# A change to a kernel

A Trainium2 kernel in raw Bass. Each change is traced through the code before it is run; then its result is given, and at the end why.

## The inputs

The reference program's inputs, by name, type and shape:

~~~text
x: float32 [64, 64, 256]
ctx_512: float32 [64, 64, 64]
L0_attn_Wq: float32 [16, 256, 16]
L0_attn_bq: float32 [16, 16]
L0_attn_Wk: float32 [4, 256, 16]
L0_attn_bk: float32 [4, 16]
L0_attn_Wv: float32 [4, 256, 16]
L0_attn_bv: float32 [4, 16]
L0_xattn_Wc: float32 [256, 256]
L0_xattn_bc: float32 [256]
L0_ffn_gate_weight: float32 [64, 256]
L0_ffn_Wg: float32 [64, 176, 256]
L0_ffn_Wu: float32 [64, 176, 256]
L0_ffn_Wd: float32 [64, 256, 176]
L0_ffn_Sg: float32 [352, 256]
L0_ffn_Su: float32 [352, 256]
L0_ffn_Sd: float32 [256, 352]
~~~

## The kernel

This version passes the check below. Parts that the changes do not touch are left out, as marked.

~~~python
import concourse.bass as bass
from concourse import mybir
from contextlib import ExitStack
F32 = mybir.dt.float32
BF16 = mybir.dt.bfloat16
I32 = mybir.dt.int32
U32 = mybir.dt.uint32
ALU = mybir.AluOpType
ACT = mybir.ActivationFunctionType
AX = mybir.AxisListType
B, S, E = 64, 64, 256
H, G, D = 16, 4, 16
NT = B * S // 128
GT = 4
NG = NT // GT
# ... lines 16 to 21 left out
FIRST, LAST = -12, 2 * NT + 10
# ... lines 23 to 27 left out
NE, M = 64, 176
# ... lines 29 to 35 left out
NB = NT * 128 // BT // 2
# ... lines 37 to 74 left out
def key_rows(g):
    h = (g - NG) // (NG // 2)
    return slice(NE * h, NE * (h + 1))
def weight_rows(g):
    h = 1 - (g - NG) // (NG // 2)
    return slice(NE * h, NE * (h + 1))
def half_blocks(g):
    i = (g - NG) % (NG // 2)
    return slice(GBL * i, GBL * (i + 1))
def half_cols(g):
    i = (g - NG) % (NG // 2)
    return slice(TOK * i, TOK * (i + 1))
# ... lines 87 to 90 left out
def crossed(m):
    return NT <= m < 2 * NT
def routed(g):
    return NG <= g < 2 * NG
def ring_uses():
    uses = []
    for m in range(FIRST, LAST):
        if crossed(m - 2):
            uses.append((("OT", m - 2), "act"))
        if 0 <= m < 2 * NT:
# ... lines 101 to 132 left out
GE = 5
MC = [(0, 128), (128, 128), (256, MS - 256)]
AT = {2 * NT + k: (k,) for k in range(8)} | {2 * NT + 8: (8, 9)}
SAVED = 6
SOON = SAVED + 4
def attention_phase(nc, ctx, mem, w):
# ... lines 139 to 212 left out
    with nc.Block() as block:
        @block.sync
        def _(sp):
# ... lines 216 to 243 left out
            rows = w["rows"][0:NT * 128, :].rearrange("(g t p) e -> g p t e", p=128, t=GT)
# ... lines 245 to 253 left out
            for g in range(2 * NG):
# ... lines 255 to 263 left out
                if g == 1:
                    late_inputs()
                    sp.dma_start(w["rows"][NT * 128:, :], zeros[0:CAP, 0:E + NE]).then_inc(s_zd, 16)
# ... lines 267 to 283 left out
        def _(pe):
# ... lines 285 to 324 left out
            def scores(m):
# ... lines 326 to 334 left out
                for c in range(2):
                    if not cross:
                        for r, b in ((0, 0), (1, 0), (0, 1), (1, 1)):
                            rows = slice(64 * r, 64 * (r + 1))
                            nc.tensor.matmul(Sc[m % 2][64 * b:64 * (b + 1), r, 256 * c:256 * (c + 1)],
                                             ident_bf[rows, rows], mask[rows, :], start=True, stop=False)
                    for r, b in ((0, 0), (1, 0), (0, 1), (1, 1)):
                        rows = slice(64 * r, 64 * (r + 1))
# ... lines 343 to 425 left out
            def shared_up(k):
                i, u = k // 6, k % 6
                (m0, n), half = MC[u // 2], u % 2
                if k == 0:
                    pe.wait_ge(s_shw, 48)
                    pe.wait_ge(s_sub, 2 * NT)
# ... lines 432 to 435 left out
                for c in range(2):
                    at = half * MS + m0
# ... lines 438 to 441 left out
            for m in range(FIRST, LAST):
                if 0 <= m - 1 < 2 * NT:
                    pv(m - 1)
                if 0 <= m + 1 < 2 * NT:
# ... lines 446 to 448 left out
                if 0 <= m < 2 * NT:
# ... lines 450 to 483 left out
        def _(act):
# ... lines 485 to 490 left out
            def xt(g, v):
# ... lines 492 to 494 left out
                cols = slice(256 * v, 256 * (v + 1))
                if is_cross(g):
                    if v == 0:
                        act.wait_ge(s_sc, 4 * (g - 1))
                    nc.scalar.activation(qT[:, g % 2, :, cols].rearrange("p c (t q) -> p c t q", t=2), src,
                                         ACT.Identity, scale=SCALE).then_inc(s_act, 1)
                else:
                    nc.scalar.copy(xhT[:, g % 2, :, cols].rearrange("p c (t q) -> p c t q", t=2), src).then_inc(s_act, 1)
            def keys(g):
# ... lines 504 to 510 left out
                if is_cross(g):
                    for t in (0, 1):
                        last = nc.scalar.copy(kT[:].rearrange("p (u t q) -> p u t q", u=2, t=2)[:, :, t, :],
# ... lines 514 to 528 left out
            def values(g):
# ... lines 530 to 535 left out
                for h in range(2):
                    rows = slice(64 * h, 64 * (h + 1))
                    last = nc.scalar.copy(vbd[rows, g % 2, :, :, h, 0:D],
                                          bank(name)[rows, :].rearrange("p (b g d) -> p b g d", g=G, d=D))
                last.then_inc(s_act, 1)
            def out_t(m):
                name = ("OT", m)
                act.wait_ge(s_fill, ring.filled(name))
                nc.scalar.copy(oT[:, m % 2].rearrange("p c q -> p (c q)"), bank(name)[:, 0:E]).then_inc(s_act, 1)
            def probs(m):
                if m >= 2:
                    act.wait_ge(s_pv, m - 1)
                for v in range(2):
                    name = (f"TP{v}", m)
                    act.wait_ge(s_fill, ring.filled(name))
                    nc.scalar.copy(ET[:, m % 2, 4 * v:4 * v + 4].rearrange("p j q -> p (j q)"),
# ... lines 552 to 563 left out
            def xn_t(g):
                for c in range(2):
                    name = (f"XN{c}", g)
                    act.wait_ge(s_fill, ring.filled(name))
                    nc.scalar.copy(xnT[:, c, TOK * (g - NG):TOK * (g - NG + 1)], bank(name)[:]).then_inc(s_act, 1)
            def logits(g):
# ... lines 570 to 573 left out
                nc.scalar.copy(logT[:], bank(name)[0:NE, :]).then_inc(s_act, 1)
# ... lines 575 to 577 left out
            def weights_t(g):
                name = ("WP", g)
                act.wait_ge(s_fill, ring.filled(name))
                nc.scalar.copy(mem["wt"][weight_rows(g), half_cols(g)], bank(name)[0:NE, :]).then_inc(s_wk, 1)
# ... lines 582 to 591 left out
            def shared_save(k):
                n, half = MC[k // 2][1], k % 2
                act.wait_ge(s_shu, k + 1)
                nc.scalar.copy(mem["su" if half else "sg"][0:n, k // 2, :], mem["banks"][(k + 2) % 4][0:n, :]).then_inc(s_shs, 1)
# ... lines 596 to 598 left out
            for m in range(FIRST, LAST):
                if crossed(m - 2):
                    out_t(m - 2)
                if 0 <= m < 2 * NT:
# ... lines 603 to 630 left out
                if 0 <= m + 1 < 2 * NT:
# ... lines 632 to 656 left out
        def _(dve):
# ... lines 658 to 686 left out
            def output(m):
# ... lines 688 to 693 left out
                nc.vector.tensor_tensor(att[:, m % 2, :].rearrange("p (h d) -> p h d", d=D), o[:, :, 0:D],
                                        rc[:, m % 2, :].unsqueeze(2).to_broadcast([128, H, D]),
                                        ALU.mult).then_inc(s_att, 1)
            def wc(m):
# ... lines 698 to 701 left out
                nc.vector.tensor_tensor(X[:, m - NT, :], bank(name)[:, 0:E], X[:, m - NT, :], ALU.add).then_inc(s_dve, 1)
            def route_stats(m):
                n = m - NT
                dve.wait_ge(s_dve, ring.saved(("WC", m))[1])
                nc.vector.bn_stats(rst[:, n % GT, :], X[:, n, :]).then_inc(s_rst, 1)
            def route_meanvar(m):
                n = m - NT
# ... lines 709 to 733 left out
            def groups_kept(g):
# ... lines 735 to 742 left out
                nc.vector.tensor_scalar(gm[:], gs2[:], 0.0, None, ALU.is_lt).then_inc(s_gm, 1)
            def experts(g):
# ... lines 745 to 757 left out
                nc.vector.tensor_scalar(wa[:, g % 2, :, key_rows(g)], tmp2[:], 0.0, None, ALU.is_lt).then_inc(s_te, 1)
            def keys(g):
# ... lines 760 to 762 left out
                nc.vector.scalar_tensor_tensor(out=blk, in0=packed, scalar=0.0, in1=desc[key_rows(g), half_blocks(g)],
                                               op0=ALU.is_gt, op1=ALU.mult).then_inc(s_blk, 1)
# ... lines 765 to 768 left out
            for m in range(FIRST, LAST):
# ... lines 770 to 773 left out
                if 0 <= m - 1 < 2 * NT:
                    recip(m - 1)
                    output(m - 1)
                if 0 <= m + 1 < 2 * NT:
# ... lines 778 to 804 left out
        def _(pool):
            def deviation(g):
# ... lines 807 to 814 left out
                nc.gpsimd.tensor_tensor(nmr[:, g % 2, :], mv[:, g % 2, :, 0], rstd[:, g % 2, :],
                                        ALU.mult).then_inc(s_pw, 1)
                pool.wait_ge(s_pw, 2 * g + 2)
                nc.gpsimd.tensor_scalar(nmr[:, g % 2, :], nmr[:, g % 2, :], -1.0, None, ALU.mult).then_inc(s_rs, 1)
            def route_deviation(g):
# ... lines 820 to 827 left out
                nc.gpsimd.tensor_tensor(rnmr[:, k, :], rmv[:, k, :, 0], rrstd[:, k, :], ALU.mult).then_inc(s_rpw, 1)
                pool.wait_ge(s_rpw, 2 * i + 2)
                nc.gpsimd.tensor_scalar(rnmr[:, k, :], rnmr[:, k, :], -1.0, None, ALU.mult).then_inc(s_rrs, 1)
            def keep(g):
                i = g - NG
                pool.wait_ge(s_gm, 5 * (i + 1))
                nc.gpsimd.tensor_tensor(tmp[:].rearrange("p t (g e) -> p (t g) e", e=NE // NGRP),
                                        lg[:].rearrange("p t (g e) -> p (t g) e", e=NE // NGRP),
                                        gm[:].unsqueeze(2).to_broadcast([128, GT * NGRP, NE // NGRP]),
                                        ALU.mult).then_inc(s_kept, 1)
                pool.wait_ge(s_kept, i + 1)
                nc.gpsimd.tensor_tensor(sc[:], tmp[:], r4[:].unsqueeze(2).to_broadcast([128, GT, NE]),
                                        ALU.mult).then_inc(s_scaled, 1)
            def weigh(g):
# ... lines 842 to 846 left out
                nc.gpsimd.tensor_tensor(wa[:, g % 2, :, weight_rows(g)], sc[:], wa[:, g % 2, :, key_rows(g)],
                                        ALU.mult).then_inc(s_wa, 1)
# ... lines 849 to 859 left out
            def values(g):
# ... lines 861 to 863 left out
                for h in range(2):
                    nc.gpsimd.tensor_scalar(vbd[:, g % 2, :, :, h, 0:D],
                                            w["ctx2"][:, i % 2].rearrange("p b (g d) -> p b g d", d=D),
                                            mem["halfmask"][:, h:h + 1], None, ALU.mult).then_inc(s_vb, 1)
# ... lines 868 to 887 left out
            for m in range(FIRST, LAST):
# ... lines 889 to 896 left out
                if m % 4 == 2 and is_cross((m + 6) // 4):
                    deviation((m + 6) // 4)
                if m % 4 == 1 and is_cross((m + 3) // 4):
                    bias((m + 3) // 4)
                if m % 4 == 1 and routed((m - 5) // 4):
                    route_deviation((m - 5) // 4)
                if m % 4 == 2 and is_cross((m + 2) // 4):
                    values((m + 2) // 4)
                if m % 4 == 3 and routed((m - 11) // 4):
                    keep((m - 11) // 4)
                if m % 4 == 0 and routed((m - 12) // 4):
                    weigh((m - 12) // 4)
                if 0 <= m - 1 < NT:
                    residual(m - 1)
def late_pieces():
    out = []
    for g in range(GE, NG):
        out += [("U", g, u) for u in range(6)] + [("D", g, t) for t in range(GT)]
    return out
def moe_phase(nc, ctx, mem, w):
    def sem(name):
        return ctx.enter_context(nc.semaphore(f"m_{name}"))
    X, ident, xnT, key, wt, kw, nz, tk, outs, top1, low, left, cand, off, bits, top2, both, thr, top, tokf, slot, mark, lastk, sg, su, hT, sh, tokens, targets = (
        mem[k] for k in ("X", "ident", "xnT", "keys", "wt", "kw", "nz", "tk", "outs", "top1", "low", "left", "cand", "off", "bits", "top2", "both", "thr", "top", "tokf", "slot",
                         "mark", "lastk", "sg", "su", "hT", "sh", "tokens", "targets"))
    xg, xT, sil, hid, wcol, own, lastone, lastrow = (
        mem[k] for k in ("xg", "xT", "sil", "hid", "wcol", "own", "lastone", "lastrow"))
    lastsb = mem["lastsb"]
    P = mem["banks"]
    sgu, sd, wgu, wd = mem["sgu"], mem["sd"], w["wgu_sb"], w["wd_sb"]
    s_w = w["s_w"]
    y0 = xnT[:].rearrange("p c n -> p (c n)").rearrange("p (g t e) -> p g t e", t=GT, e=E)
    wgu_words = wgu[:].rearrange("p j n -> p (j n)")
    y1 = [wgu_words[:, GT * E * g:GT * E * (g + 1)] for g in range(5)]
    y1 += [tk[:, GT * E * g:GT * E * (g + 1)] for g in range(2)]
    y1 = [y.rearrange("p (t e) -> p t e", e=E) for y in y1] + [sh]
    sums = [y[0:NT * 128, :].rearrange("(g t p) e -> g p t e", p=128, t=GT) for y in w["sums"]]
    out_rows = w["out"].rearrange("(g t p) e -> g p t e", p=128, t=GT)
    XP, GP, DP = P[0:2], P[2:4], P[4:6]
# ... lines 936 to 947 stand in the diff
    def ups(g, u):
        return 6 * g + u + 1 - SOON
    def silus(g, u):
        return u // 2 + 1 if g == 0 else 3 + 6 * (g - 1) + u + 1
    s_one = sem("columns")
    s_slot = sem("slots")
    s_up = sem("up")
    s_sil = sem("silu")
    s_hid = sem("hidden")
    s_dn = sem("down")
    s_sh = sem("down_saved")
    s_add = sem("added")
    s_top = sem("top")
    s_cut = sem("cut")
    s_merge = sem("halves_merged")
    s_mcut = sem("merge_cut")
    s_nz = sem("keys_or_none")
    s_top1 = sem("blocks_top")
    s_cut1 = sem("blocks_cut")
    s_unp = sem("unpacked")
    s_min = sem("last_block")
    s_bit = sem("last_bits")
    s_tk = sem("tokens_keys")
    s_thr = sem("threshold")
    s_tok = sem("token_step")
    s_tt = sem("tokens_t")
    s_list = sem("tokens_ready")
    s_over = sem("over")
    s_late = sem("late_filled")
    s_lsil = sem("late_silu")
    s_lhid = sem("late_hidden")
    s_ladd = sem("late_added")
    s_g = [sem(f"gathered{j}") for j in range(EB)]
    s_x = sem("rows_t")
    s_xe = sem("rows_t_saved")
    s_wc = sem("slot_weights")
    s_gu = sem("gate_up")
    s_esil = sem("expert_silu")
    s_h = sem("expert_hidden")
    s_d = sem("expert_down")
    s_o = sem("weighted")
    s_s = [sem(f"added{k}") for k in range(2)]
    s_l = [sem(f"last_stored{j}") for j in range(EB)]
    s_last = sem("lasts")
    s_y = [sem(f"sums_loaded{g}") for g in range(NG)]
    s_ov = sem("overflow_rows")
    s_xo = sem("overflow_added")
    s_sum = sem("sum")
    s_res = sem("result")
    s_out = sem("stored")
    def late_drained(k):
        kind, g, n = LATE[k]
        i = g - GE
        if kind == "D":
            return s_ladd, GT * i + n + 1
        return (s_lsil if n % 2 == 0 else s_lhid), 3 * i + n // 2 + 1
    with nc.Block() as block:
        @block.sync
        def _(sp):
            def store_last(e):
                sp.wait_ge(s_o, e + 1)
                sp.dma_start(w["lasts"][e:e + 1, :], outs[CAP - 1:CAP, e % EB, :]).then_inc(s_l[e % EB], 16)
            for j in range(EB):
                sp.dma_start(wgu[:, j, :], w["wgu"][j]).then_inc(s_w[j], 16)
                sp.dma_start(wd[:, j, :], w["wd"][j]).then_inc(s_w[j], 16)
            for e in range(NE):
                if e + EB < NE:
                    sp.wait_ge(s_gu, e + 1)
                    sp.dma_start(wgu[:, e % EB, :], w["wgu"][e + EB]).then_inc(s_w[e % EB], 16)
                    sp.wait_ge(s_d, e + 1)
                    sp.dma_start(wd[:, e % EB, :], w["wd"][e + EB]).then_inc(s_w[e % EB], 16)
                if e >= 1:
                    store_last(e - 1)
            store_last(NE - 1)
            for j in range(EB):
                sp.wait_ge(s_l[j], 16 * (NE // EB))
            for h in range(2):
# ... lines 1025 to 1031 stand in the diff
            for g in ORDER:
                if g == 3:
                    sp.wait_ge(s_late, UP7[-1] + 1)
                sp.dma_start(y0[:, g], sums[0][g]).then_inc(s_y[g], 16)
                sp.dma_start(y1[g], sums[1][g]).then_inc(s_y[g], 16)
        @block.tensor
        def _(pe):
            def up(g, u, out):
                c, k = u // 2, u % 2
                m0, m = MC[c]
                for e in range(2):
                    last = nc.tensor.matmul(out[0:m, :], sgu[:, e, k * MS + m0:k * MS + m0 + m],
                                            xnT[:, e, TOK * g:TOK * (g + 1)], start=e == 0, stop=e == 1)
                return last
            def overflow_rows(n, out, start):
                at = 128 * (n % (NT // 2))
                rows = weight_rows(NG + n // GT)
                return nc.tensor.matmul(out, wt[rows, at:at + 128], lastsb[rows, :], start=start, stop=True)
            def down(t, out, more=False):
                for c, (m0, m) in enumerate(MC):
                    last = nc.tensor.matmul(out, hT[0:m, c, 128 * t:128 * (t + 1)], sd[0:m, c, :],
                                            start=c == 0, stop=c == 2 and not more)
                return last
            def tokens_t():
                pe.wait_ge(s_sil, silus(GE - 1, 0))
                pe.wait_ge(s_tok, 7)
                nc.tensor.transpose(P[0][0:CAP, 0:NE], tokf[NE:128, :], ident[NE:128, NE:128]).then_inc(s_tt, 1)
            def early_up(g):
                for u in range(6):
                    if ups(g, u) <= 0:
                        continue
                    if g == GE - 1 and u == 5:
                        tokens_t()
# ... lines 1065 to 1077 stand in the diff
                if k < 2:
                    pe.wait_ge(s_sh, 2 * (GE - 1) + k + 1)
                else:
                    pe.wait_ge(*late_drained(k - 2))
                if kind == "U":
# ... lines 1083 to 1090 stand in the diff
                j = e % EB
                pe.wait_ge(s_g[j], 16 * (e // EB + 1))
                if e >= 2:
# ... lines 1094 to 1099 stand in the diff
                last.then_inc(s_x, 1)
            def gate_up(e):
                j = e % EB
                pe.wait_ge(s_w[j], 32 * (e // EB + 1))
                pe.wait_ge(s_xe, e + 1)
                if e >= 2:
                    pe.wait_ge(s_h, e - 1)
                for u in range(4):
                    for c in range(2):
                        last = nc.tensor.matmul(GP[e % 2][0:MH, CAP * u:CAP * (u + 1)],
                                                wgu[:, j, 4 * MH * c + MH * u:4 * MH * c + MH * (u + 1)],
                                                xT[:, e % 2, c, :], start=c == 0, stop=c == 1)
                last.then_inc(s_gu, 1)
            def expert_down(e):
                j = e % EB
                pe.wait_ge(s_h, e + 1)
                if e >= 2:
                    pe.wait_ge(s_o, e - 1)
                for u in range(2):
                    last = nc.tensor.matmul(DP[e % 2][0:CAP, 0:E], hid[:, e % 2, u, :],
                                            wd[:, j, E * u:E * (u + 1)], start=u == 0, stop=u == 1)
# ... lines 1121 to 1131 stand in the diff
                    rows_t(e)
                if 0 <= e - 1 < NE:
                    gate_up(e - 1)
                if e >= 2:
                    expert_down(e - 2)
            def overflow(b):
                if b >= 6:
                    pe.wait_ge(s_xo, b - 5)
# ... lines 1140 to 1158 stand in the diff
        @block.scalar
        def _(act):
            def gate(g):
                for c, (m0, m) in enumerate(MC):
                    if g == 0:
                        nc.scalar.activation(sg[0:m, c, :], sg[0:m, c, :], ACT.Silu).then_inc(s_sil, 1)
                        continue
                    if ups(g, 2 * c) > 0:
                        act.wait_ge(s_up, ups(g, 2 * c))
                    act.wait_ge(s_hid, 3 * (g - 1) + c + 1)
                    nc.scalar.activation(sg[0:m, c, :], P[2 * c][0:m, :], ACT.Silu).then_inc(s_sil, 1)
# ... lines 1170 to 1181 stand in the diff
                    c, m = n // 2, MC[n // 2][1]
                    act.wait_ge(s_late, k + 1)
                    if g == GE:
                        act.wait_ge(s_hid, 3 * GE)
                    else:
                        act.wait_ge(s_lhid, 3 * (g - GE - 1) + c + 1)
                    nc.scalar.activation(sg[0:m, c, :], P[6 + k % 2][0:m, :], ACT.Silu).then_inc(s_lsil, 1)
            def save(e):
                act.wait_ge(s_x, e + 1)
                if e >= 2:
                    act.wait_ge(s_gu, e - 1)
                nc.scalar.copy(xT[:, e % 2].rearrange("p c s -> p (c s)"), XP[e % 2][:, 0:2 * CAP]).then_inc(s_xe, 1)
            def silu(e):
                act.wait_ge(s_gu, e + 1)
                if e >= 2:
                    act.wait_ge(s_h, e - 1)
                nc.scalar.activation(sil[:, e % 2], GP[e % 2][0:MH, 0:2 * CAP], ACT.Silu).then_inc(s_esil, 1)
# ... lines 1199 to 1209 stand in the diff
                    save(e)
                if e >= 1:
                    silu(e - 1)
            def store(i):
# ... lines 1214 to 1229 stand in the diff
        def _(pool):
            def hidden(g):
                for c, (m0, m) in enumerate(MC):
                    pool.wait_ge(s_sil, silus(g, 2 * c + 1))
                    if g >= 1:
                        pool.wait_ge(s_dn, 2 * g)
                    nc.gpsimd.tensor_tensor(hT[0:m, c, :], sg[0:m, c, :], su[0:m, c, :], ALU.mult).then_inc(s_hid, 1)
            def add(g):
                pool.wait_ge(s_sh, 2 * (g + 1))
                nc.gpsimd.tensor_tensor(X[:, GT * g:GT * (g + 1), :], X[:, GT * g:GT * (g + 1), :], sh[:],
                                        ALU.add).then_inc(s_add, 1)
            def last_token():
                rows = slice(0, 128)
                pool.wait_ge(s_min, 4)
                pool.wait_ge(s_slot, 2)
                v = lastk[rows, 0:1]
                base, left = lastk[rows, 1:2], lastk[rows, 2:3]
                nc.gpsimd.tensor_scalar(base, v, -(UNIT - 1) / 2, ROUND, ALU.add, ALU.add).then_inc(s_bit, 1)
                pool.wait_ge(s_bit, 1)
                nc.gpsimd.tensor_scalar(base, base, -ROUND, None, ALU.add).then_inc(s_bit, 1)
                pool.wait_ge(s_bit, 2)
                nc.gpsimd.tensor_tensor(left, v, base, ALU.subtract).then_inc(s_bit, 1)
                nc.gpsimd.tensor_scalar(off[rows, :], off[rows, :], base, None, ALU.subtract).then_inc(s_bit, 1)
                for i in range(BT):
                    bit = float(2 ** (BT - 1 - i))
                    pool.wait_ge(s_bit, 4 + 2 * i)
                    nc.gpsimd.tensor_scalar(bits[rows, i:i + 1], left, bit, bit, ALU.is_ge, ALU.mult).then_inc(s_bit, 1)
                    pool.wait_ge(s_bit, 5 + 2 * i)
                    nc.gpsimd.tensor_tensor(left, left, bits[rows, i:i + 1], ALU.subtract).then_inc(s_bit, 1)
                pool.wait_ge(s_bit, 4 + 2 * BT)
                nc.gpsimd.tensor_scalar(bits[rows, :], bits[rows, :], 0.0, None, ALU.is_gt).then_inc(s_bit, 1)
                pool.wait_ge(s_bit, 5 + 2 * BT)
                nc.gpsimd.tensor_tensor(off[rows, :], off[rows, :], bits[rows, :], ALU.mult).then_inc(s_bit, 1)
                pool.wait_ge(s_bit, 6 + 2 * BT)
                nc.gpsimd.tensor_scalar(bits[rows, :], bits[rows, :], 0.0, -NOKEY, ALU.is_equal, ALU.mult).then_inc(s_bit, 1)
                pool.wait_ge(s_bit, 7 + 2 * BT)
                nc.gpsimd.tensor_tensor(off[rows, :], off[rows, :], bits[rows, :], ALU.add).then_inc(s_bit, 1)
            def gather(e):
                j = e % EB
# ... lines 1269 to 1274 left out
            def scatter(e):
                pool.wait_ge(s_o, e + 1)
# ... lines 1277 to 1289 left out
            for m, fill in ((own, 0.0), (lastone, 1.0), (lastrow, float(NT * 128 + CAP - 1))):
# ... lines 1291 to 1293 left out
            nc.gpsimd.tensor_scalar(nz[:], key[:], 0.0, NOKEY, ALU.is_equal, ALU.mult).then_inc(s_nz, 1)
# ... lines 1295 to 1298 left out
            nc.gpsimd.iota(tk[:], pattern=[[-UNIT, NT * 64]], base=NT * 128 * UNIT, channel_multiplier=0,
                           allow_small_or_imprecise_dtypes=True).then_inc(s_tk, 1)
# ... lines 1301 to 1303 left out
            for g in range(3, GE - 1):
# ... lines 1305 to 1321 left out
        def _(dve):
            def late_drain(k):
                kind, g, n = LATE[k]
                out = P[6 + k % 2]
                if kind == "U" and n % 2 == 1:
                    c, m = n // 2, MC[n // 2][1]
                    dve.wait_ge(s_late, k + 1)
                    dve.wait_ge(s_lsil, 3 * (g - GE) + c + 1)
                    nc.vector.tensor_tensor(hT[0:m, c, :], sg[0:m, c, :], out[0:m, :], ALU.mult).then_inc(s_lhid, 1)
                elif kind == "D":
                    x = X[:, GT * g + n, :]
                    dve.wait_ge(s_late, k + 1)
                    nc.vector.tensor_tensor(x, out[:, 0:E], x, ALU.add).then_inc(s_ladd, 1)
            def early_hidden(g):
                for c, (m0, m) in enumerate(MC):
                    dve.wait_ge(s_sil, silus(g, 2 * c + 1))
                    dve.wait_ge(s_dn, 2 * g)
                    nc.vector.tensor_tensor(hT[0:m, c, :], sg[0:m, c, :], su[0:m, c, :], ALU.mult).then_inc(s_hid, 1)
            def early_add(g):
                dve.wait_ge(s_sh, 2 * (g + 1))
                nc.vector.tensor_tensor(X[:, GT * g:GT * (g + 1), :], X[:, GT * g:GT * (g + 1), :], sh[:],
                                        ALU.add).then_inc(s_add, 1)
            def weights(e):
                j = e % EB
                dve.wait_ge(s_g[j], 16 * (e // EB + 1))
                nc.vector.tensor_scalar(wcol[:, j:j + 1], xg[:, j, E + e:E + e + 1], own[:], lastone[:],
                                        ALU.mult, ALU.add).then_inc(s_wc, 1)
            def hidden(e):
                dve.wait_ge(s_esil, e + 1)
                if e >= 2:
                    dve.wait_ge(s_d, e - 1)
                nc.vector.tensor_tensor(hid[:, e % 2].rearrange("p u s -> p (u s)"), sil[:, e % 2],
                                        GP[e % 2][0:MH, 2 * CAP:4 * CAP], ALU.mult).then_inc(s_h, 1)
            def weigh(e):
                j = e % EB
                dve.wait_ge(s_d, e + 1)
                dve.wait_ge(s_wc, e + 1)
                if e >= EB:
                    dve.wait_ge(s_s[e % 2], 16 * ((e - EB) // 2 + 1))
# ... lines 1361 to 1366 stand in the diff
                if r >= 1:
                    dve.wait_ge(s_cut1, r)
                nc.vector.max(top1[:, 8 * r:8 * r + 8], src[:]).then_inc(s_top1, 1)
                if r < rounds - 1:
                    dve.wait_ge(s_top1, r + 1)
                    nc.vector.match_replace(kw[:], top1[:, 8 * r:8 * r + 8], src[:], 0.0).then_inc(s_cut1, 1)
            dve.wait_ge(s_nz, 2)
            nc.vector.tensor_reduce(lastk[:, 3:4], nz[:], AX.X, ALU.min).then_inc(s_min, 1)
            dve.wait_ge(s_top1, rounds)
            nc.vector.tensor_scalar(low[:], top1[:], -(UNIT - 1) / 2, ROUND, ALU.add, ALU.add).then_inc(s_unp, 1)
            dve.wait_ge(s_unp, 1)
            nc.vector.tensor_scalar(low[:], low[:], -ROUND, None, ALU.add).then_inc(s_unp, 1)
            dve.wait_ge(s_min, 1)
            nc.vector.tensor_copy(lastk[NE:128, 4:5], lastk[0:NE, 3:4]).then_inc(s_min, 1)
            nc.vector.tensor_copy(lastk[0:NE, 4:5], lastk[NE:128, 3:4]).then_inc(s_min, 1)
            dve.wait_ge(s_unp, 2)
            nc.vector.tensor_tensor(left[:], top1[:], low[:], ALU.subtract).then_inc(s_unp, 1)
            dve.wait_ge(s_min, 3)
            nc.vector.tensor_tensor(lastk[:, 0:1], lastk[:, 3:4], lastk[:, 4:5], ALU.min).then_inc(s_min, 1)
            for i in range(BT):
                bit = float(2 ** (BT - 1 - i))
                dve.wait_ge(s_unp, 3 * i + 3)
                nc.vector.tensor_scalar(cand[:, i, :], left[:], bit, None, ALU.is_ge).then_inc(s_unp, 1)
                dve.wait_ge(s_unp, 3 * i + 4)
                nc.vector.scalar_tensor_tensor(out=left[:], in0=cand[:, i, :], scalar=-bit, in1=left[:],
                                               op0=ALU.mult, op1=ALU.add).then_inc(s_unp, 1)
                nc.vector.scalar_tensor_tensor(out=cand[:, i, :], in0=low[:], scalar=float(UNIT * i), in1=cand[:, i, :],
                                               op0=ALU.subtract, op1=ALU.mult).then_inc(s_unp, 1)
            dve.wait_ge(s_unp, 3 * BT + 3)
            every = cand[:].rearrange("p i s -> p (i s)")
            for r in range(rounds):
                if r >= 1:
                    dve.wait_ge(s_cut, r)
                nc.vector.max(top2[:, 8 * r:8 * r + 8], every).then_inc(s_top, 1)
                dve.wait_ge(s_top, r + 1)
                if r < rounds - 1:
                    nc.vector.match_replace(every, top2[:, 8 * r:8 * r + 8], every, 0.0).then_inc(s_cut, 1)
            nc.vector.tensor_copy(both[NE:128, 0:CAP], top2[0:NE, :]).then_inc(s_merge, 1)
            nc.vector.tensor_copy(both[NE:128, CAP:2 * CAP], top2[NE:128, :]).then_inc(s_merge, 1)
            dve.wait_ge(s_merge, 2)
            for r in range(CAP // 8):
                if r >= 1:
                    dve.wait_ge(s_mcut, r)
                nc.vector.max(top[NE:128, 8 * r:8 * r + 8], both[NE:128, :]).then_inc(s_merge, 1)
                dve.wait_ge(s_merge, r + 3)
                nc.vector.match_replace(both[NE:128, :], top[NE:128, 8 * r:8 * r + 8], both[NE:128, :],
                                        0.0).then_inc(s_mcut, 1)
            dve.wait_ge(s_mcut, CAP // 8)
            nc.vector.tensor_copy(thr[NE:128, :], top[NE:128, CAP - 2:CAP - 1]).then_inc(s_thr, 1)
            nc.vector.tensor_scalar(thr[0:NE, :], top[NE:128, CAP - 2:CAP - 1], float(UNIT * NT * 64), None,
                                    ALU.add).then_inc(s_thr, 1)
            dve.wait_ge(s_bit, 8 + 2 * BT)
            nc.vector.tensor_reduce(lastk[NE:128, 2:3], off[NE:128, :], AX.X, ALU.max).then_inc(s_tok, 1)
            nc.vector.tensor_scalar(mark[NE:128, :], top[NE:128, :], 0.0, None, ALU.is_equal).then_inc(s_tok, 1)
            dve.wait_ge(s_tok, 1)
            nc.vector.tensor_scalar(lastk[NE:128, 5:6], lastk[NE:128, 2:3], float(-UNIT * NT * 128),
                                    NOKEY + UNIT * (CAP - 1), ALU.is_lt, ALU.mult).then_inc(s_tok, 1)
            dve.wait_ge(s_tok, 2)
            dve.wait_ge(s_slot, 1)
            nc.vector.tensor_tensor(mark[NE:128, :], mark[NE:128, :], slot[NE:128, :], ALU.mult).then_inc(s_tok, 1)
            dve.wait_ge(s_tok, 3)
            nc.vector.tensor_tensor(lastk[NE:128, 2:3], lastk[NE:128, 2:3], lastk[NE:128, 5:6],
                                    ALU.add).then_inc(s_tok, 1)
            dve.wait_ge(s_tok, 4)
            nc.vector.scalar_tensor_tensor(out=mark[NE:128, :], in0=top[NE:128, :], scalar=-1.0,
                                           in1=mark[NE:128, :], op0=ALU.mult, op1=ALU.add).then_inc(s_tok, 1)
            dve.wait_ge(s_tok, 6)
            nc.vector.tensor_scalar(tokf[NE:128, 0:CAP - 1], mark[NE:128, 0:CAP - 1], 1.0 / UNIT, float(NT * 128),
# ... lines 1435 to 1454 stand in the diff
                if e < NE:
# ... lines 1456 to 1461 stand in the diff
                dve.wait_ge(s_ov, b + 1)
                xt = X[:, 2 * b:2 * b + 2, :]
                nc.vector.tensor_tensor(xt, P[b % 6][:].rearrange("p (t e) -> p t e", e=E), xt, ALU.add).then_inc(s_xo, 1)
# ... lines 1465 to 1498 stand in the diff
    with ctx:
        def sb(name, shape, dt=F32):
            return stack[-1].enter_context(nc.sbuf_tensor(name, shape, dt))
        def pb(name, shape, dt=F32):
            return stack[-1].enter_context(nc.psum_tensor(name, shape, dt))
        stack = [ctx]
        rows_d = nc.dram_tensor("rows_d", (NT * 128 + CAP, E + NE), F32, kind="Internal").ap()
        sums_d = [nc.dram_tensor(f"sum{k}_d", (NT * 128 + CAP, E), F32, kind="Internal").ap() for k in range(2)]
        lasts_d = nc.dram_tensor("lasts_d", (NE, E), F32, kind="Internal").ap()
        mem = {}
        mem["X"] = sb("X", [128, NT, E])
        mem["ident"] = sb("ident", [128, 128])
        mem["half_pow"] = sb("half_pow", [128, GT])
        mem["mv"] = sb("mv", [128, GT, 2])
        mem["st"] = sb("st", [128, GT, 6])
        mem["rstd"] = sb("rstd", [128, GT])
        w = dict(gate=gate, x=x, ctx=ctx_rows, wq=wq, bq=bq, wk=wk, bk=bk, wv=wv, bv=bv, wc=wc, bc=bc, rows=rows_d,
                 sums=sums_d, lasts=lasts_d, wgu=wgu, wd=wd, sgu=sgu, sd=sd, out=out)
        mem["keys"] = sb("keys", [128, NB])
        mem["wt"] = sb("wt", [128, NT * 64])
        early = ExitStack()
        stack.append(early)
        mem["xnT"] = sb("xnT", [128, 2, NT * 128])
        mem["kbd"] = [sb(f"kbd{k}", [128, 2, GB, HQ, S]) for k in range(2)]
        old = [k[:].rearrange("p c b h q -> p (c b h q)") for k in mem["kbd"]]
        room = dict(sgu=(0, 0, 2, 2 * MS), sd=(0, 4 * MS, 3, E), sg=(0, 4 * MS + 3 * E, 3, TOK), su=(1, 0, 3, TOK),
                    hT=(1, 3 * TOK, 3, TOK), sh=(1, 6 * TOK, GT, E))
        for name, (k, at, c, n) in room.items():
            mem[name] = old[k][:, at:at + c * n].rearrange("p (c n) -> p c n", n=n)
        mem["Sc"] = [pb(f"Sc{k}", [128, 2, 512]) for k in range(2)]
        mem["O"] = pb("O", [128, 512])
        mem["ring"] = [pb(f"ring{k}", [128, 512]) for k in range(NR)]
        mem["banks"] = [mem["Sc"][k // 2][:, k % 2] for k in range(4)] + [mem["O"][:]] + [r[:] for r in mem["ring"]]
        attn = ExitStack()
        stack.append(attn)
        for name, shape in (("gate", [128, 2, NE]), ("desc", [128, NB]), ("pack", [128, 128 // BT]), ("logT", [NE, TOK]), ("lg", [128, GT, NE]),
                            ("m4", [128, GT]), ("r4", [128, GT]), ("sc", [128, GT, NE]), ("gs", [128, GT * NGRP]),
                            ("gs2", [128, GT * NGRP]), ("g8", [128, GT, 8]), ("gm", [128, GT * NGRP]),
                            ("tmp", [128, GT, NE]), ("tmp2", [128, GT, NE]), ("t8", [128, GT, 8]),
# ... lines 1538 to 1555 left out
        mem["E"] = sb("E", [128, 2, H * S])
# ... lines 1557 to 1578 left out
        with nc.Block() as block:
            @block.gpsimd
            def _(pool):
# ... lines 1582 to 1594 left out
                for h in range(2):
                    pool.wait_ge(s_const, 4 + h)
                    nc.gpsimd.iota(mem["desc"][NE * h:NE * (h + 1), :], pattern=[[-BT * UNIT, NB]],
                                   base=(NT * 128 - BT * NB * h) * UNIT, channel_multiplier=0,
# ... lines 1599 to 1627 left out
        for name, shape in (("kw", [128, NB]), ("nz", [128, NB]), ("tk", [128, NT * 64]), ("outs", [CAP, EB, E]), ("top1", [128, CAP]),
                            ("low", [128, CAP]), ("left", [128, CAP]), ("cand", [128, BT, CAP]), ("off", [128, BT]), ("bits", [128, BT]),
                            ("top2", [128, CAP]), ("both", [128, 2 * CAP]),
                            ("thr", [128, 1]), ("top", [128, CAP]), ("tokf", [128, CAP]), ("slot", [128, CAP]),
# ... lines 1632 to 1672 left out
~~~

## The check

Each version is built for the chip and then run in the instruction-level simulator with its race detector on. The run must end, and the outputs must be finite and agree with the reference within bounds. A version can fail by a data race, a semaphore race, a deadlock, NaN or inf, wrong values, a read of memory that it has not written, or a refusal by the build. The simulator fills memory that was never written with NaN and refuses most reads of bytes that still belong to an earlier tile.

## Change 1, to the kernel above

~~~diff
--- before.py
+++ after.py
@@ -936,12 +936,13 @@
     LATE = late_pieces()
     LU = {(g, u): k for k, (kind, g, u) in enumerate(LATE) if kind == "U"}
     LD = {(g, t): k for k, (kind, g, t) in enumerate(LATE) if kind == "D"}
-    AHEAD = 2
     PER = 6 + GT
-    BEHIND = len(LATE) - 2 * PER
-    SLOTS = {(NE - 1) * (k - AHEAD) // (BEHIND - AHEAD): k for k in range(AHEAD, BEHIND)}
-    UP6, DOWN6 = range(BEHIND, BEHIND + 6), range(BEHIND + 6, BEHIND + PER)
-    UP7, DOWN7 = range(BEHIND + PER, BEHIND + PER + 6), range(BEHIND + PER + 6, len(LATE))
+    BEHIND = len(LATE) - PER - GT
+    LEAD = 4
+    SLOTS = {LEAD + (NE - LEAD) * k // BEHIND: k for k in range(BEHIND)}
+    DOWN6 = range(BEHIND, BEHIND + GT)
+    UP7, DOWN7 = range(BEHIND + GT, BEHIND + PER), range(BEHIND + PER, len(LATE))
+    OV = 2 * (NG - 1)
     ORDER = [g for g in range(NG) if g % 4 != 3] + [g for g in range(NG) if g % 4 == 3]
     def at_slot(e):
         return SLOTS.get(e)
@@ -1025,7 +1026,7 @@
                 sp.dma_start(lastsb[NE * h:NE * (h + 1), :], w["lasts"]).then_inc(s_last, 16)
             sp.wait_ge(s_gu, NE)
             sp.wait_ge(s_d, NE)
-            sp.wait_ge(s_over, 1)
+            sp.wait_ge(s_over, 2)
             sp.wait_ge(s_add, GE)
             for k in range(2):
                 sp.wait_ge(s_s[k], 16 * NE // 2)
@@ -1065,13 +1066,12 @@
                     if g >= 2:
                         pe.wait_ge(s_sil, silus(g - 1, u))
                     up(g, u, P[u]).then_inc(s_up, 1)
-            def early_down(g):
-                for b in range(2):
-                    if g >= 1:
-                        pe.wait_ge(s_sh, 2 * (g - 1) + b + 1)
-                    pe.wait_ge(s_hid, 3 * (g + 1))
-                    down(2 * b, P[6 + b][:, 0:E])
-                    down(2 * b + 1, P[6 + b][:, E:2 * E]).then_inc(s_dn, 1)
+            def early_down(g, b):
+                if g >= 1:
+                    pe.wait_ge(s_sh, 2 * (g - 1) + b + 1)
+                pe.wait_ge(s_hid, 3 * (g + 1))
+                down(2 * b, P[6 + b][:, 0:E])
+                down(2 * b + 1, P[6 + b][:, E:2 * E]).then_inc(s_dn, 1)
             def late(k):
                 kind, g, n = LATE[k]
                 out = P[6 + k % 2]
@@ -1083,8 +1083,8 @@
                     up(g, n, out).then_inc(s_late, 1)
                 else:
                     pe.wait_ge(s_lhid, 3 * (g - GE + 1))
-                    last = down(n, out[:, 0:E], k >= BEHIND)
-                    if k >= BEHIND:
+                    last = down(n, out[:, 0:E], k in DOWN7)
+                    if k in DOWN7:
                         last = overflow_rows(GT * g + n, out[:, 0:E], False)
                     last.then_inc(s_late, 1)
             def rows_t(e):
@@ -1094,6 +1094,7 @@
                     pe.wait_ge(s_xe, e - 1)
                 elif e == 0:
                     pe.wait_ge(s_list, 2)
+                    pe.wait_ge(s_sil, silus(GE - 1, 5))
                 for c in range(2):
                     last = nc.tensor.transpose(XP[e % 2][0:128, CAP * c:CAP * (c + 1)],
                                                xg[:, j, 128 * c:128 * (c + 1)], ident[0:CAP, 0:CAP])
@@ -1121,11 +1122,11 @@
                 last.then_inc(s_d, 1)
             for g in range(1, GE):
                 early_up(g)
-                early_down(g - 1)
-            early_down(GE - 1)
-            for k in range(AHEAD):
-                late(k)
+                for b in range(2):
+                    early_down(g - 1, b)
             for e in range(NE + 2):
+                if LEAD - 2 <= e < LEAD:
+                    early_down(GE - 1, e - LEAD + 2)
                 if at_slot(e) is not None:
                     late(at_slot(e))
                 if e < NE:
@@ -1140,19 +1141,15 @@
                 for t in range(2):
                     last = overflow_rows(2 * b + t, P[b % 6][:, E * t:E * (t + 1)], True)
                 last.then_inc(s_ov, 1)
-            for k in UP6:
-                late(k)
-            pe.wait_ge(s_last, 32)
-            pe.wait_ge(s_over, 1)
-            pe.wait_ge(s_xe, NE)
-            pe.wait_ge(s_o, NE)
-            for b in range(6):
-                overflow(b)
             for k in DOWN6:
                 late(k)
             for k in UP7:
                 late(k)
-            for b in range(6, 12):
+            pe.wait_ge(s_last, 32)
+            pe.wait_ge(s_over, 2)
+            pe.wait_ge(s_xe, NE)
+            pe.wait_ge(s_o, NE)
+            for b in range(OV):
                 overflow(b)
             for k in DOWN7:
                 late(k)
@@ -1170,12 +1167,11 @@
                     if ups(g, 2 * c + 1) > 0:
                         act.wait_ge(s_up, ups(g, 2 * c + 1))
                     nc.scalar.copy(su[0:m, c, :], P[2 * c + 1][0:m, :]).then_inc(s_sil, 1)
-            def save_down(g):
-                for b in range(2):
-                    act.wait_ge(s_dn, 2 * g + b + 1)
-                    if g >= 1:
-                        act.wait_ge(s_add, g)
-                    nc.scalar.copy(sh[:, 2 * b:2 * b + 2, :].rearrange("p t e -> p (t e)"), P[6 + b][:]).then_inc(s_sh, 1)
+            def save_down(g, b):
+                act.wait_ge(s_dn, 2 * g + b + 1)
+                if g >= 1:
+                    act.wait_ge(s_add, g)
+                nc.scalar.copy(sh[:, 2 * b:2 * b + 2, :].rearrange("p t e -> p (t e)"), P[6 + b][:]).then_inc(s_sh, 1)
             def late_silu(k):
                 kind, g, n = LATE[k]
                 if kind == "U" and n % 2 == 0:
@@ -1199,11 +1195,11 @@
             gate(0)
             for g in range(1, GE):
                 gate(g)
-                save_down(g - 1)
-            save_down(GE - 1)
-            for k in range(AHEAD):
-                late_silu(k)
+                for b in range(2):
+                    save_down(g - 1, b)
             for e in range(NE + 1):
+                if LEAD - 1 <= e <= LEAD:
+                    save_down(GE - 1, e - LEAD + 1)
                 if at_slot(e) is not None:
                     late_silu(at_slot(e))
                 if e < NE:
@@ -1214,16 +1210,9 @@
                 g = ORDER[i]
                 act.wait_ge(s_res, i + 1)
                 act.dma_start(out_rows[g], X[:, GT * g:GT * (g + 1), :]).then_inc(s_out, 16)
-            for k in UP6:
+            for k in UP7:
                 late_silu(k)
-            store(0)
-            store(1)
-            for k in UP7[0:2]:
-                late_silu(k)
-            store(2)
-            for k in UP7[2:6]:
-                late_silu(k)
-            for i in range(3, NG):
+            for i in range(NG):
                 store(i)
             act.wait_ge(s_out, 16 * NG)
         @block.gpsimd
@@ -1361,6 +1350,13 @@
                     dve.wait_ge(s_l[j], 16 * (e // EB))
                 nc.vector.tensor_scalar(outs[:, j, :], DP[e % 2][0:CAP, 0:E], wcol[:, j:j + 1], None,
                                         ALU.mult).then_inc(s_o, 1)
+            def kept_weights(half):
+                if half == 0:
+                    dve.wait_ge(s_thr, 2)
+                    dve.wait_ge(s_tk, 1)
+                cols = slice(NT * 32 * half, NT * 32 * (half + 1))
+                nc.vector.scalar_tensor_tensor(out=wt[:, cols], in0=tk[:, cols], scalar=thr[:], in1=wt[:, cols],
+                                               op0=ALU.is_lt, op1=ALU.mult).then_inc(s_over, 1)
             rounds = CAP // 8
             for r in range(rounds):
                 src = key if r == 0 else kw
@@ -1435,20 +1431,14 @@
                                     ALU.mult, ALU.add)
             nc.vector.tensor_scalar(tokf[NE:128, CAP - 1:CAP], lastk[NE:128, 2:3], 1.0 / UNIT, float(NT * 128),
                                     ALU.mult, ALU.add).then_inc(s_tok, 1)
+            kept_weights(0)
             dve.wait_ge(s_tt, 1)
             nc.vector.tensor_copy(tokens[:], P[0][0:CAP, 0:NE]).then_inc(s_list, 1)
             dve.wait_ge(s_one, 6)
             nc.vector.tensor_scalar(targets[:], P[0][0:CAP, 0:NE], own[:], lastrow[:], ALU.mult,
                                     ALU.add).then_inc(s_list, 1)
+            kept_weights(1)
             early_hidden(GE - 1)
-            early_add(GE - 2)
-            dve.wait_ge(s_thr, 2)
-            dve.wait_ge(s_tk, 1)
-            nc.vector.scalar_tensor_tensor(out=wt[:], in0=tk[:], scalar=thr[:], in1=wt[:], op0=ALU.is_lt,
-                                           op1=ALU.mult).then_inc(s_over, 1)
-            early_add(GE - 1)
-            for k in range(AHEAD):
-                late_drain(k)
             for e in range(NE + 2):
                 if 0 <= e - 1 < NE:
                     hidden(e - 1)
@@ -1456,6 +1446,10 @@
                     weights(e)
                 if e >= 2:
                     weigh(e - 2)
+                if e == 1:
+                    early_add(GE - 2)
+                if e == LEAD:
+                    early_add(GE - 1)
                 if at_slot(e) is not None:
                     late_drain(at_slot(e))
             def overflow(b):
@@ -1465,34 +1459,28 @@
             def result(i):
                 g = ORDER[i]
                 dve.wait_ge(s_sum, i + 1)
-                if g < NG - 2:
+                if g < NG - 1:
                     dve.wait_ge(s_xo, 2 * g + 2)
                 else:
-                    dve.wait_ge(s_ladd, GT * (g - GE + 1))
+                    dve.wait_ge(s_ladd, GT * (NG - GE))
                 x = X[:, GT * g:GT * (g + 1), :]
                 nc.vector.tensor_tensor(x, x, y0[:, g], ALU.add).then_inc(s_res, 1)
+            for k in DOWN6:
+                late_drain(k)
+            for k in UP7:
+                late_drain(k)
             dve.wait_ge(s_add, GE)
-            dve.wait_ge(s_ladd, GT)
-            for k in UP6:
-                late_drain(k)
+            dve.wait_ge(s_ladd, 2 * GT)
             for b in range(6):
                 overflow(b)
-            for k in DOWN6:
-                late_drain(k)
             result(0)
             result(1)
-            for k in UP7[0:2]:
-                late_drain(k)
+            for b in range(6, OV):
+                overflow(b)
             result(2)
-            for k in UP7[2:6]:
-                late_drain(k)
-            for b in range(6, 12):
-                overflow(b)
-            result(3)
-            result(4)
             for k in DOWN7:
                 late_drain(k)
-            for i in range(5, NG):
+            for i in range(3, NG):
                 result(i)
 def decoder_layer(nc, x, ctx_rows, wq, bq, wk, bk, wv, bv, wc, bc, gate, sgu, sd, wgu, wd, out):
     ctx = ExitStack()
~~~

### Trace

1. The hunks, in diff order.
 - Constants: `AHEAD` and `UP6` go. `BEHIND`, `SLOTS`, `DOWN6`, `UP7` and `DOWN7` are redefined; `LEAD` and `OV` are new.
 - SP: the wait on `s_over` goes from 1 to 2.
 - PE: `early_down` takes `b`. Only `DOWN7` carries overflow rows. `rows_t(0)` gains a wait on `s_sil`. `early_down(GE-1, b)` moves into the expert loop (P[6], P[7]). The tail is reordered.
 - ACT: `save_down` takes `b`, and group 4's calls move into the loop. `UP7` silus precede all stores.
 - DVE: `kept_weights` splits the `wt` update in two (`s_over`). `early_add` moves into the loop (`X`, `sh`, `s_add`). The `result` waits and the tail order change.

2. Constants. NT=32, NG=8, GE=5, so `LATE` has 30 pieces: U5 0-5, D5 6-9, U6 10-15, D6 16-19, U7 20-25, D7 26-29. `BEHIND` = 30-10-4 = 16, `DOWN6` = 16..19, `UP7` = 20..25, `DOWN7` = 26..29, `OV` = 14. `SLOTS` = 4+60k//16: k=0 at 4, 1 at 7, 2 at 11, 5 at 22, 6 at 26, 15 at 60. The step of 3.75 leaves no duplicate key, and 60 lies inside all three loops (66, 65, 66 trips). Every piece is issued once.

3. Does `rows_t(0)` overwrite banks still being read? `early_up(4)` fills P[0]..P[5]. The old order reached `rows_t` through `early_down(4)`, which waits `s_hid` 15. The new wait is `silus(4,5)` = 3+18+5+1 = 27. `gate(0)` gives 3 and gates 1 to 4 give 24, total 27, so it is reachable and means all six banks have been read. P[0] also holds the token transpose; `pe.wait_ge(s_list, 2)` covers both DVE reads. XP[1], GP and DP follow on the same PE queue.

4. Can the moved `early_down(4, b)` hang? PE e=2 waits `s_sh` 7 and `s_hid` 15, and e=3 waits `s_sh` 8. Those `s_sh` counts come from `save_down(3, b)`, before ACT's loop. `s_hid` 15 comes from `early_hidden(4)`, before DVE's loop, which itself needs `s_dn` 8 from `early_down(3, 1)`, before PE's loop. ACT e=3 runs `save_down(4,0)`: `s_dn` 9 from PE e=2, and `s_add` 4 from `early_add(3)` at DVE e=1. DVE e=1 first runs `hidden(0)`, needing `silu(0)` at ACT e=1. No cycle. ACT e=4 needs `s_dn` 10 from PE e=3. DVE e=4 runs `early_add(4)`, needing `s_sh` 10 from ACT e=4, after `hidden(3)`, which needs `silu(3)` later in that same ACT trip; ACT there waits for PE's `late(0)`, `s_hid` 15 and expert work, not for DVE e=4.

5. Is `sh` safe? `early_add(3)` waits `s_sh` 8; `save_down(4,0)` overwrites only after `s_add` 4. `early_add(4)` waits `s_sh` 10. The printed `if g >= 1: act.wait_ge(s_add, g)` closes this. The number of Pool adds is in left-out lines, but the DVE's two are unchanged in count and order.

6. First late pieces. `late(0)` at PE e=4 waits `s_sh` 9, so P[6] has been copied; `late(1)` at e=7 waits 10 for P[7]. `late_silu(0)` waits `s_hid` 15 before it overwrites `sg`. `late_drain(1)` overwrites `hT` after `s_late` 2; the Trainium skill's TensorE page says matmuls start and complete in program order, so both `early_down(4)` calls have finished reading `hT` by then.

7. Middle and boundary. `late(6)` at e=26 waits `late_drained(4)` = `s_lsil` 3 and then `s_lhid` 3, which DVE's drain of piece 5 at e=22 supplies. `late(10)` waits `late_drained(8)` = `s_ladd` 3. `late_drain(11)` writes `hT` after `s_late` 12, beyond D5's last piece, k=9. `late(16)`, after the loop, waits `s_lsil` 6 and `s_lhid` 6, the latter from DVE e=60. No piece waits on a drain of a later trip.

8. The split `wt` update. NT*32 = 1024 columns per half, two halves of 2048. Operands are SBUF `tk` and `wt` at partition 0 and a `[128,1]` scalar `thr`, the old form. Half 0 waits `s_thr` 2, incremented earlier on DVE, and `s_tk` 1, from Pool's iota, which is printed before the expert work. Half 1 stands behind those waits on the same queue. Could PE read `wt` half done? `pe.wait_ge(s_over, 2)` stands before every `overflow` and before `DOWN7`. `sp.wait_ge(s_over, 2)` protects `tk` from the `y1[5]` and `y1[6]` loads. Whether left-out Pool lines use `s_over` is not shown.

9. Is any overflow row added twice or missed? Overflow b=0..13 covers tiles 0..27, groups 0 to 6. Tiles 28..31 are in `DOWN7`, with `more` true and `overflow_rows(..., False)` continuing the accumulation. D6 now stops with its own `down`. Each tile gets it exactly once.

10. PE and DVE tails. PE: D6, U7, waits, overflow 0..13, D7. DVE: D6 drains, U7 drains, `s_add` 5, `s_ladd` 8, overflow 0..5, results 0 and 1, overflow 6..13, result 2, D7 drains, the rest. ACT: U7 silus, then stores. `late(18)` waits `s_ladd` 5, first D6 drain; `late(20)` waits 7; `late(22)` waits `s_lsil` 7. All are supplied before the supplier blocks. PE overflow 6 waits `s_xo` 1 and 11 waits 6, both met by DVE's first six; 12 waits 7, met by DVE overflow 6. Banks 0 to 5 are free by `s_xe` 64 and `s_o` 64. `s_ladd` 8 orders D5 and D6 before the overflow additions to the same `X` tiles.

11. Can results 0 to 2 block the overflows behind them? `ORDER` is 0,1,2,4,5,6,3,7. Results 0 and 1 need `s_xo` 2 and 4, at which point six are done, and sums of groups 0 and 1. Their SP loads wait only for expert work, `s_over`, `s_add` and the scatters, none behind DVE's tail. Pool's summing lines are left out. Result 2 needs 6; groups 4, 5, 6 and 3 need 10, 12, 14 and 8; group 7 needs `s_ladd` 12. All are reached.

12. Do the loads into `y0` hit `xnT` too soon? `y0[g]` takes 1024 words. Groups 6 and 7 of `xnT` lie under `y0[3]` and `y0[7]`, loaded last after `s_late` ≥ `UP7[-1]+1` = 26, all ups done. Group 5 lies under `y0[2]` and `y0[6]`; its last up is at PE e=22, long before the `s_gu` 64 that SP waits for. `y1[7]` is `sh`, released by `s_add` 5.

13. Weighing. No fault was found. The riskiest access is `rows_t(0)` and its successors writing P[0]..P[2] without `early_down(4)` in front; `pe.wait_ge(s_sil, silus(GE - 1, 5))` closes it. The remaining doubt lies in left-out Pool lines. The forecast is a pass.

Verdict before the run: it passes the check (chance of passing: 90 in 100).

### Result

The version passed the check. It also gave the right result on a Trainium2 chip.

## Why change 1 passed

A near version failed with a data race:

~~~text
PsumBankConflict: PSUM bank conflict (core 0): PE WRITE(Sc0) and the earlier Activation READ(Sc0) both use PSUM bank 1, partitions 0-31, and nothing orders them: the earlier instruction is Activation instruction #496 and engine PE is only synchronized with Activation instructions through #495.
Prior Instruction I-9115 : ACT TensorCopy wait:S[m_up]>=16 out=[dt.float32@kbd1_set:[[4096, 128], [1, 512]]] in=[dt.float32@Sc0_set+512:[[1024, 128], [1, 512]]]  update:S[m_silu]++1
[cut]
~~~

From that version to this one:

~~~diff
--- before.py
+++ after.py
@@ -1095,4 +1095,5 @@
                 elif e == 0:
                     pe.wait_ge(s_list, 2)
+                    pe.wait_ge(s_sil, silus(GE - 1, 5))
                 for c in range(2):
                     last = nc.tensor.transpose(XP[e % 2][0:128, CAP * c:CAP * (c + 1)],
~~~

The tightest place is the transposes' reuse of P[1]. The old order put `early_down(4)` before `rows_t`, and its `pe.wait_ge(s_hid, 3 * (g + 1))` (15) covered every copy out of P[0] to P[5]. This change moves that call to trips 2 and 3, so the hunk's `pe.wait_ge(s_sil, silus(GE - 1, 5))` takes its place: 3 + 18 + 5 + 1 = 27, the last of 3 + 24 ScalarE increments.

The near version lacks only that line. Its message names a ScalarE copy from `Sc0_set+512` into `kbd1_set`, waiting on `m_up` 16. `ups(4, 1)` = 24 + 1 + 1 - 10 = 16, so it is the `su` copy of `gate(4)`, c = 0, which raises `s_sil` to 23. PE had waited only for `silus(4, 0)` = 22 in `tokens_t`, which protects P[0]. The PE instruction is cut from the message; likely it is `rows_t(1)`, whose `XP[1]` is P[1]. It carries no `s_xe` wait, and `gate_up(0)`, which does, is issued after it.

The deciding rule comes from the message and the Trainium skill's PSUM page: two engines on one bank and quadrant need an order between them. By that page the unordered pair could also collide on a chip; the near version there is not run.

The trace in hindsight. The forecast was right. Step 3 decided it: it asked whether `rows_t(0)` overwrites banks still being read and closed that with 27, the line whose absence breaks the near version. It did not single out P[1], the bank in the message. The recount agrees on the slots 4, 7, 11, 22, 26 and 60, `s_sh` 7 to 10, `s_ladd` 5, 7, 8 and 12, and `s_xo` 1, 6 and 7. Steps 5, 8 and 11 touched left-out Pool lines (adds, any use of `s_over`, sums); the passing run settles those doubts for the simulator, and the chip run gave the right result.

To carry over. When a call is moved later on the TensorE queue, list the waits it carried for the instructions that now run ahead of it, and check each reused PSUM bank, including the second buffer's first use, against its last reader on another engine.
